# A change to a kernel

A Trainium2 kernel in raw Bass. Each change is traced through the code before it is run; then its result is given, and at the end why.

## The inputs

From the reference program:

~~~python
kernel_name = 'mk_perceiver_d1_seqx_r2_0d6eca'
~~~

The reference program's inputs, by name, type and shape:

~~~text
x: float32 [1, 256, 512]
ctx_1024: float32 [1, 25088, 512]
L0_xattn_Wq: float32 [512, 512]
L0_xattn_bq: float32 [512]
L0_xattn_Wk: float32 [512, 512]
L0_xattn_bk: float32 [512]
L0_xattn_Wv: float32 [512, 512]
L0_xattn_bv: float32 [512]
L0_attn_w_in: float32 [1536, 512]
L0_attn_kernel_offsets: float32 [16, 16]
L0_attn_kernel_amplitudes: float32 [16, 16]
L0_attn_kernel_sharpness: float32 [16, 16]
L0_ffn_Wg: float32 [512, 8]
L0_ffn_W1: float32 [8, 512, 1024]
L0_ffn_W2: float32 [8, 512, 1024]
L0_ffn_W3: float32 [8, 1024, 512]
~~~

## The kernel

This version passes the check below. Parts that the changes do not touch are left out, as marked.

~~~python
from contextlib import ExitStack
import concourse.bass as bass
from concourse import mybir
ALU = mybir.AluOpType
ACT = mybir.ActivationFunctionType
F16 = mybir.dt.float16
F32 = mybir.dt.float32
I32 = mybir.dt.int32
AX = mybir.AxisListType.X
P = 128
D = 512
DT = D // P
T = 256
S = 25088
CH = 512
NCH = S // CH
HC = CH // 2
NB = 8
DK = 64
# ... lines 20 to 27 stand in the diff
K2 = 16
E = 8
HID = 1024
PIECE = 256
NPC = HID // PIECE
NJ = E * NPC
FW_SCALE = 32.0
HH_SCALE = 64.0
def exists(c, n, count=NCH):
    return not isinstance(c, int) or 0 <= c + n < count
def after(c, n, least=0):
    return not isinstance(c, int) or c + n >= least
def back(c, u, lag, per=NB):
    return (c, u - lag) if u >= lag else (c - 1, u - lag + per)
def layer(nc, x, ctxt, wq, bq, wk, bk, wv, bv, w_in, offs, amps, shrp, wg, w1, w2, w3, out):
# ... lines 43 to 55 stand in the diff
        stream = sb("stream", [P, 2, D], F32)
        bn6 = sb("bn6", [P, 2, 6], F32)
        mv = sb("mv", [P, 2, 2], F32)
        rstd = sb("rstd", [P, 2], F32)
        bvb = sb("bvb", [P, D], F32)
        bq_sb = sb("bq_sb", [P, DT], F32)
# ... lines 62 to 64 left out
        l_acc = sb("l_acc", [P, 2 * NB], F32)
        nmax = [sb(f"nmax{i}", [P, 2 * NB], F32) for i in range(2)]
        lsum = [sb(f"lsum{i}", [P, 2 * NB], F32) for i in range(2)]
# ... lines 68 to 74 stand in the diff
        cross = ExitStack()
        ctx_f = [sb(f"ctx_f{i}", [P, DT, CH], F32, cross) for i in range(2)]
        ctx_s = [[sb(f"ctx_s{i}{k}", [P, DT, CH], F16, cross) for k in range(2)] for i in range(2)]
# ... lines 78 to 101 stand in the diff
        gate = sb("gate", [P, 12, 2, E], F32)
        gone = sb("gone", [P, 8, 2], F32)
        comb = sb("comb", [P, 2 * E], F32)
        x_s = [sb(f"x_s{k}", [P, DT, T], F16) for k in range(2)]
        wst = sb("wst", [P, 4, 3, 1024], F32)
        wsp = [sb(f"wsp{k}", [P, 2, 3, 1024], F16) for k in range(2)]
# ... lines 108 to 115 stand in the diff
        pool_step, ident_ready, sel_ready = sem("pool_step"), sem("ident_ready"), sem("sel_ready")
        dve_step, act_step = sem("dve_step"), sem("act_step")
        rel_ready, tisa_arg, tisa_exp = sem("rel_ready"), sem("tisa_arg"), sem("tisa_exp")
        tisa_summed, tisa_out = sem("tisa_summed"), sem("tisa_out")
        var_ready, root_done = sem("var_ready"), sem("root_done")
        ln_done, ln_turned, xT_ready = sem("ln_done"), sem("ln_turned"), sem("xT_ready")
        q_done, q_ready, w_high, w_split = sem("q_done"), sem("q_ready"), sem("w_high"), sem("w_split")
        state_ready = sem("state_ready")
# ... lines 124 to 149 stand in the diff
            step(1)
            with eng.Fori(2, E - 1, 1) as r:
                step(r)
            step(E - 1)
# ... lines 154 to 184 stand in the diff
                    src = w[j] if isinstance(j, int) else w[bass.ds(j, 1)].rearrange("a p c -> p (a c)")
                    sp.dma_start(wst[:, i, n, :], src).then_inc(piece_loaded[i], 16)
            for i in range(4):
                load_piece(i, i)
            with sp.Fori(4, NJ - 3, 4) as j:
                for i in range(4):
                    sp.wait_ge(piece_low, 3 * (j + (i - 3)))
                    load_piece(j + i, i)
            sp.wait_ge(combined, 2 * E)
            sp.dma_start(out.rearrange("a (t r) d -> t (a r) d", r=2), stream[:, :, :]).then_inc(out_stored, 16)
            sp.wait_ge(out_stored, 16)
        @block.gpsimd
        def _(pool):
            pool.dma_start(bq_sb[:, :], bq).then_inc(small_loaded, 16)
            pool.dma_start(bk_sb[:, :], bk).then_inc(small_loaded, 16)
            pool.dma_start(bvb[:, :], bv.partition_broadcast(P)).then_inc(small_loaded, 16)
            pool.dma_start(tsm[:, 0, :], offs).then_inc(small_loaded, 16)
            pool.dma_start(tsm[:, 1, :], amps).then_inc(small_loaded, 16)
            pool.dma_start(tsm[:, 2, :], shrp).then_inc(small_loaded, 16)
            pool.memset(ident[:, :], 0.0).then_inc(pool_step, 1)
            pool.memset(tsel[:, :, :], 1.0).then_inc(pool_step, 1)
# ... lines 206 to 224 left out
            def rescale(c, half, odd):
# ... lines 226 to 233 left out
                pool.tensor_tensor(out=l_acc[:, cols], in0=l_acc[:, cols], in1=alpha[:, cols],
                                   op=ALU.mult).then_inc(l_step, 1)
# ... lines 236 to 238 left out
                pool.tensor_tensor(out=l_acc[:, cols], in0=l_acc[:, cols], in1=lsum[odd][:, cols],
                                   op=ALU.add).then_inc(scaled, 1)
            def step(c, odd):
                for u in range(NB):
                    if exists(c, 2) and u % 2 == 0:
                        k = c + 2
                        ctx_lows(k, odd, (u // 2,))
                    if exists(c, -1) and u == 1:
                        rescale(c - 1, 1, 1 - odd)
                    if exists(c, 0) and u == 5:
                        rescale(c, 0, odd)
# ... lines 250 to 252 left out
        def _(act):
            def root(i):
# ... lines 255 to 263 stand in the diff
                        act.wait_ge(ctx_loaded[odd], 8 * k + (16 - 8 * odd))
# ... lines 265 to 271 stand in the diff
                                   bias=bk_s[64:128, g:g + 1]).then_inc(proj_high, 1)
                else:
                    act.activation(v_s[odd][0][:, g - 4, :], ps, ACT.Copy).then_inc(proj_high, 1)
            def alphas(c, half):
# ... lines 276 to 278 left out
                if after(c, -1):
                    act.wait_ge(scaled, n - 1)
                act.activation(alpha[:, cols], dmax[:, cols], ACT.Exp).then_inc(alpha_done, 1)
            def step(c, odd):
                for u in range(NB):
# ... lines 284 to 294 stand in the diff
                            act.wait_ge(scaled, 2 * (c - 2) + u // 4 + 1)
                        for r in range(2):
                            col = 2 * u + r
                            ins = act.activation(prob[:, u % 4, r * HC:(r + 1) * HC], ps_s[:, u % 2, r * HC:(r + 1) * HC],
                                                 ACT.Exp, bias=nmax[odd][:, col:col + 1], scale=LOGIT_SCALE,
                                                 accum_out=lsum[odd][:, col:col + 1])
                        ins.then_inc(exp_done, 1)
                    if exists(c, 2) and u % 2 == 0:
                        k = c + 2
                        ctx_highs(k, odd, (u // 2,))
                    if exists(c, -1) and u == 0:
# ... lines 306 to 327 stand in the diff
                    act.wait_ge(t2_done, h - 1)
                for r in range(2):
                    ins = act.activation(prob2[:, h % 2, r * T:(r + 1) * T], logit[:, h % 2, r * T:(r + 1) * T], ACT.Exp,
                                         bias=nmax2[:, h % 2, r:r + 1], accum_out=lsum2[:, r, h:h + 1])
# ... lines 332 to 336 left out
            def piece_highs(j, i, parts):
                for n in parts:
# ... lines 339 to 342 left out
                    act.activation(wsp[0][:, i % 2, n, :], wst[:, i, n, :], ACT.Copy, scale=FW_SCALE).then_inc(piece_high, 1)
            piece_highs(0, 0, range(3))
            act.wait_ge(xT_ready, 6)
            act.activation(x_s[0][:, :, :], xnT[:, :, :], ACT.Copy).then_inc(x_high, 1)
            act.wait_ge(gate_diff, 1)
            act.activation(gone[:, 5, :], gone[:, 4, :], ACT.Exp).then_inc(gate_exp, 1)
            def expert(e):
                for u in range(8):
                    if exists(e, 0, E):
# ... lines 352 to 355 left out
                        act.activation(act_sb[:, u % 2, :], ps_proj[:, u % 2, 0:T], ACT.Silu,
                                       scale=1.0 / FW_SCALE).then_inc(silu_done, 1)
# ... lines 358 to 366 left out
        def _(dve):
            chain, roots = [0], [0]
            def link(ins):
                chain[0] += 1
                ins.then_inc(dve_step, 1)
                dve.wait_ge(dve_step, chain[0])
            def layernorm(src):
                for r in range(2):
                    ins = dve.bn_stats(bn6[:, r, :], src[:, r, :])
                link(ins)
                for r in range(2):
                    ins = dve.bn_aggr(mv[:, r, :], bn6[:, r, :])
                link(ins)
                dve.tensor_scalar(rstd[:, :], mv[:, :, 1], EPS, None, ALU.add).then_inc(var_ready, 1)
                roots[0] += 1
                dve.wait_ge(root_done, roots[0])
                link(dve.reciprocal(rstd[:, :], rstd[:, :]))
                for r in range(2):
                    ins = dve.tensor_scalar(xn[:, r, :], src[:, r, :], mv[:, r, 0:1], rstd[:, r:r + 1],
                                            ALU.subtract, ALU.mult)
                ins.then_inc(ln_done, 1)
            def turned(i):
# ... lines 389 to 410 stand in the diff
            dve.wait_ge(sel_ready, 1)
# ... lines 412 to 438 stand in the diff
                        dve.wait_ge(s_done, NB * c + u + 1)
                        dve.tensor_reduce(cmax[:, u % 4, :], ps_s[:, u % 2, :].rearrange("p (r k) -> p r k", r=2), AX,
# ... lines 441 to 446 left out
                        dve.scalar_tensor_tensor(out=nmax[odd][:, 2 * u:2 * u + 2], in0=cmax[:, u % 4, :], scalar=-LOGIT_SCALE,
                                                 in1=nmax[1 - odd][:, 2 * u:2 * u + 2], op0=ALU.mult,
                                                 op1=ALU.min).then_inc(nmax_done, 1)
# ... lines 450 to 456 stand in the diff
                                ins = dve.scalar_tensor_tensor(out=k_s[po][z0:z1, 2 * g + b, :], in0=ps[a0:a1, :],
                                                               scalar=bk_s[a0:a1, g:g + 1], in1=k_s[po][a0:a1, 2 * g + b, :],
                                                               op0=ALU.add, op1=ALU.subtract)
# ... lines 460 to 470 stand in the diff
                            n = 2 * dc + half
                            dve.wait_ge(nmax_done, NB * dc + 4 * half + 4)
                            if after(dc, -1):
# ... lines 474 to 485 stand in the diff
            link(dve.reciprocal(l_acc[:, :], l_acc[:, :]))
            acc3 = o_acc[:, :, :, :].rearrange("p u r d -> p (u r) d")
            link(dve.tensor_tensor(acc3, acc3, l_acc[:, :].unsqueeze(2).to_broadcast([P, 2 * NB, DK]), ALU.mult))
            for r in range(2):
                ins = dve.scalar_tensor_tensor(out=stream[:, r, :].rearrange("p (u d) -> p u d", u=NB),
                                               in0=o_acc[:, :, r, :], scalar=1.0 / (P_SCALE * W_SCALE),
                                               in1=xb[:, r, :].rearrange("p (u d) -> p u d", u=NB), op0=ALU.mult, op1=ALU.add)
# ... lines 493 to 501 stand in the diff
                if h >= 2:
                    dve.wait_ge(exp2_done, h - 1)
# ... lines 504 to 513 stand in the diff
            for r in range(2):
                ins = dve.tensor_tensor(xn[:, r, :].rearrange("p (h d) -> p h d", h=H2),
# ... lines 516 to 522 stand in the diff
                for n in parts:
                    dve.wait_ge(piece_high, 3 * j + n + 1)
                    dve.scalar_tensor_tensor(out=wsp[1][:, i % 2, n, :], in0=wst[:, i, n, :], scalar=FW_SCALE,
                                             in1=wsp[0][:, i % 2, n, :], op0=ALU.mult, op1=ALU.subtract).then_inc(piece_low, 1)
            piece_lows(0, 0, range(3))
            dve.wait_ge(x_high, 1)
            dve.tensor_tensor(x_s[1][:, :, :], xnT[:, :, :], x_s[0][:, :, :], ALU.subtract).then_inc(x_split, 1)
# ... lines 530 to 558 left out
            def expert(e):
                for u in range(8):
                    if exists(e, 0, E):
# ... lines 562 to 565 left out
                        dve.scalar_tensor_tensor(out=hh[:, u % 2, :], in0=ps_proj[:, u % 2, T:2 * T], scalar=HH_SCALE / FW_SCALE,
                                                 in1=act_sb[:, u % 2, :], op0=ALU.mult, op1=ALU.mult).then_inc(hh_done, 1)
# ... lines 568 to 571 left out
                        dve.tensor_tensor(hh_s[1][:, u % 4, :], hh[:, u % 2, :], hh_s[0][:, u % 4, :],
                                          ALU.subtract).then_inc(hh_low, 1)
                        if exists(j, 0, NJ):
                            piece_lows(j, i, (2,) if u % 2 == 1 else ())
                    if u == 1 and exists(e, -1, E):
                        dve.wait_ge(y_done, 8 * e)
                        for r in range(2):
                            if after(e, -2):
                                dve.wait_ge(combined, 2 * (e - 2) + r + 1)
                            col = e + (E * r - 1)
                            wt = comb[:, col:col + 1] if isinstance(e, int) else comb[:, bass.ds(col, 1)]
                            dve.scalar_tensor_tensor(out=stream[:, r, :], in0=ps_o[:, r, :], scalar=wt, in1=stream[:, r, :],
                                                     op0=ALU.mult, op1=ALU.add).then_inc(combined, 1)
            expert_steps(dve, expert)
        @block.tensor
        def _(pe):
            THREE = ((0, 0), (1, 0), (0, 1))
            def turn(i):
# ... lines 590 to 620 stand in the diff
                            for part in range(2):
# ... lines 622 to 654 stand in the diff
                            pe.wait_ge(added, 2 * vc + vu // 4 - 1)
                        for r in range(2):
                            col = (vu % 4) * 2 * DK + r * DK
# ... lines 658 to 713 stand in the diff
                                    start=(t == 0), stop=(t == DT - 1))
            ins.then_inc(gate_done, 1)
            pe.wait_ge(x_split, 1)
            def expert(e):
                for u in range(8):
                    if exists(e, 0, E):
# ... lines 720 to 724 left out
                        for m in range(2):
                            for t in range(DT):
                                for k, (a, b) in enumerate(THREE):
                                    col = t * PIECE + (u % 2) * P
# ... lines 729 to 777 left out
~~~

## The check

Each version is built for the chip and then run in the instruction-level simulator with its race detector on. The run must end, and the outputs must be finite and agree with the reference within bounds. A version can fail by a data race, a semaphore race, a deadlock, NaN or inf, wrong values, a read of memory that it has not written, or a refusal by the build. The simulator fills memory that was never written with NaN and refuses most reads of bytes that still belong to an earlier tile.

## Change 1, to the kernel above

~~~diff
--- before.py
+++ after.py
@@ -20,8 +20,11 @@
 W_SCALE = 16.0
 Q_SCALE = 4.0
 P_SCALE = 4096.0
+A_SCALE = 16.0
 LOGIT_SCALE = 1.0 / (W_SCALE * Q_SCALE * DK ** 0.5)
 N_START = 1e30
+TURN_LAG = 2
+PV_LAG = 5
 EPS = 1e-5
 H2 = 16
 HD = D // H2
@@ -43,13 +46,12 @@
     with ExitStack() as ctx:
         def sb(name, shape, dt, stack=ctx):
             return stack.enter_context(nc.sbuf_tensor(name, shape, dt))
-        def psum(name):
-            return ctx.enter_context(nc.psum_tensor(name, [P, 2, 512], F32))
+        def psum(name, banks):
+            return ctx.enter_context(nc.psum_tensor(name, [P, banks, 512], F32))
         def sem(name):
             return ctx.enter_context(nc.semaphore(name))
         tisa_dram = nc.dram_tensor("tisa_scores", (H2, 2, T), F32, kind="Internal")
         ident = sb("ident", [P, P], F32)
-        x_sb = sb("x_sb", [P, 2, D], F32)
         xb = sb("xb", [P, 2, D], F32)
         xn = sb("xn", [P, 2, D], F32)
         xnT = sb("xnT", [P, DT, T], F32)
@@ -68,7 +70,7 @@
         dmax = sb("dmax", [P, 2 * NB], F32)
         alpha = sb("alpha", [P, 2 * NB], F32)
         cmax = sb("cmax", [P, 4, 2], F32)
-        tisa = sb("tisa", [P, H2, 3, P], F32)
+        w_in_sb = sb("w_in_sb", [P, DT, 3 * D], F32)
         tsm = sb("tsm", [P, 3, 2], F32)
         nabs = sb("nabs", [P, 2], F32)
         tsel = sb("tsel", [P, 2, H2], F32)
@@ -78,24 +80,26 @@
         wk_s = [sb(f"wk_s{k}", [P, DT, D], F16, cross) for k in range(2)]
         wv_s = [sb(f"wv_s{k}", [P, DT, D], F16, cross) for k in range(2)]
         q_s = [sb(f"q_s{k}", [P, NB, T], F16, cross) for k in range(2)]
-        prob = sb("prob", [P, 4, 2 * HC], F32, cross)
-        pt_s = [sb(f"pt_s{k}", [P, 4, 512], F16, cross) for k in range(2)]
+        k_s = [sb(f"k_s{i}", [P, NB, CH], F16, cross) for i in range(2)]
+        v_s = [[sb(f"v_s{i}{k}", [P, 4, D], F16, cross) for k in range(2)] for i in range(2)]
         setup = ExitStack()
         w_f = [sb(f"w_f{i}", [P, DT, D], F32, setup) for i in range(3)]
         q_f = sb("q_f", [P, DT, T], F32, setup)
+        tisa_e = sb("tisa_e", [P, 2, 2 * T], F32, setup)
         rel = sb("rel", [P, 2 * T], F32, setup)
         reli = sb("reli", [P, 2 * T], I32, setup)
         setup.close()
-        k_s = [sb(f"k_s{i}", [P, NB, CH], F16, cross) for i in range(2)]
-        v_s = [[sb(f"v_s{i}{k}", [P, 4, D], F16, cross) for k in range(2)] for i in range(2)]
+        prob = sb("prob", [P, 4, 2 * HC], F32, cross)
+        p_s = sb("p_s", [P, 4, 2, 2 * HC], F16, cross)
+        pt_s = sb("pt_s", [P, NB, 2, 4, P], F16, cross)
         cross.close()
-        w_in_sb = sb("w_in_sb", [P, DT, 3 * D], F32)
-        kT = sb("kT", [P, DT, T], F32)
-        qT = sb("qT", [P, DT, T], F32)
-        v2 = sb("v2", [P, 2, D], F32)
+        tisa = sb("tisa", [P, H2, 3, P], F32)
+        kT_s = [sb(f"kT_s{k}", [P, DT * T], F16) for k in range(2)]
+        qT_s = [sb(f"qT_s{k}", [P, DT * T], F16) for k in range(2)]
+        v2_s = [sb(f"v2_s{k}", [P, 2 * D], F16) for k in range(2)]
         logit = sb("logit", [P, 2, 2 * T], F32)
         prob2 = sb("prob2", [P, 2, 2 * T], F32)
-        pT2 = sb("pT2", [P, 2, 512], F32)
+        pT2_s = [sb(f"pT2_s{k}", [P, 2, 512], F16) for k in range(2)]
         nmax2 = sb("nmax2", [P, 2, 2], F32)
         lsum2 = sb("lsum2", [P, 2, H2], F32)
         wg_sb = sb("wg_sb", [P, DT, E], F32)
@@ -108,8 +112,11 @@
         act_sb = sb("act_sb", [P, 2, T], F32)
         hh = sb("hh", [P, 2, T], F32)
         hh_s = [sb(f"hh_s{k}", [P, 4, T], F16) for k in range(2)]
-        ps_proj, ps_s, ps_t, ps_o = psum("ps_proj"), psum("ps_s"), psum("ps_t"), psum("ps_o")
-        x_loaded, w_loaded, small_loaded = sem("x_loaded"), sem("w_loaded"), sem("small_loaded")
+        ps_proj, ps_s, ps_o = psum("ps_proj", 4), psum("ps_s", 2), psum("ps_o", 2)
+        turned_p = [sem(f"turned_p{u}") for u in range(NB)]
+        may_turn = sem("may_turn")
+        wk_loaded, wv_loaded = sem("wk_loaded"), sem("wv_loaded")
+        x_loaded, wq_loaded, small_loaded = sem("x_loaded"), sem("wq_loaded"), sem("small_loaded")
         ctx_loaded = [sem("ctx_loaded0"), sem("ctx_loaded1")]
         tisa_stored, tisa_loaded, w_in_loaded = sem("tisa_stored"), sem("tisa_loaded"), sem("w_in_loaded")
         piece_loaded, out_stored = [sem(f"piece_loaded{i}") for i in range(4)], sem("out_stored")
@@ -124,26 +131,29 @@
         ctx_high, ctx_low = sem("ctx_high"), sem("ctx_low")
         proj_done, proj_high, proj_low = sem("proj_done"), sem("proj_high"), sem("proj_low")
         s_done, cmax_done, nmax_done, exp_done = sem("s_done"), sem("cmax_done"), sem("nmax_done"), sem("exp_done")
-        t_done, pt_high, pt_low, pv_done = sem("t_done"), sem("pt_high"), sem("pt_low"), sem("pv_done")
+        p_high, p_low, pv_done = sem("p_high"), sem("p_low"), sem("pv_done")
         dmax_done, alpha_done, scaled, added = sem("dmax_done"), sem("alpha_done"), sem("scaled"), sem("added")
         l_step = sem("l_step")
         stream_ready = sem("stream_ready")
-        qkv_done, k2_ready, q2_ready, v2_ready = sem("qkv_done"), sem("k2_ready"), sem("q2_ready"), sem("v2_ready")
+        qkv_done, qkv_high, qkv_low = sem("qkv_done"), sem("qkv_high"), sem("qkv_low")
         s2_done, logit_done, nmax2_done, exp2_done = sem("s2_done"), sem("logit_done"), sem("nmax2_done"), sem("exp2_done")
-        t2_done, pt2_ready, pv2_done = sem("t2_done"), sem("pt2_ready"), sem("pv2_done")
+        t2_done, pt2_high, pt2_low, pv2_done = sem("t2_done"), sem("pt2_high"), sem("pt2_low"), sem("pv2_done")
         gate_done, gate_diff, gate_exp, x_high, x_split = sem("gate_done"), sem("gate_diff"), sem("gate_exp"), sem("x_high"), sem("x_split")
         piece_high, piece_low = sem("piece_high"), sem("piece_low")
         hg_done, silu_done, hh_done, hh_high, hh_low = sem("hg_done"), sem("silu_done"), sem("hh_done"), sem("hh_high"), sem("hh_low")
         y_done, combined = sem("y_done"), sem("combined")
+        LOOP_END = NCH - 5
         CROSS_PV = NB * NCH
+        KQV = ((kT_s, ps_proj[:, 0:2, :].rearrange("p b c -> p (b c)")), (qT_s, ps_proj[:, 2:4, :].rearrange("p b c -> p (b c)")),
+               (v2_s, ps_o[:, :, :].rearrange("p b c -> p (b c)")))
         block = ctx.enter_context(nc.Block())
         def cross_steps(eng, step):
             for c in (-1, 0, 1):
                 step(c, c % 2)
-            with eng.Fori(2, NCH - 3, 2) as r:
+            with eng.Fori(2, LOOP_END - 1, 2) as r:
                 step(r, 0)
                 step(r + 1, 1)
-            for c in range(NCH - 3, NCH + 1):
+            for c in range(LOOP_END, NCH + 1):
                 step(c, c % 2)
         def expert_steps(eng, step):
             step(0)
@@ -154,31 +164,33 @@
             step(E)
         @block.sync
         def _(sp):
-            sp.dma_start(x_sb[:, :, :], x.rearrange("a (t r) d -> t (a r) d", r=2)).then_inc(x_loaded, 16)
-            sp.dma_start(w_f[0][:, :, :], wq).then_inc(w_loaded, 16)
-            sp.dma_start(w_f[1][:, :, :], wk).then_inc(w_loaded, 16)
-            sp.dma_start(ctx_f[0][:, :, :], ctxt[0]).then_inc(ctx_loaded[0], 16)
-            sp.dma_start(w_f[2][:, :, :], wv).then_inc(w_loaded, 16)
-            sp.dma_start(ctx_f[1][:, :, :], ctxt[1]).then_inc(ctx_loaded[1], 16)
+            def load_chunk(k, odd):
+                src = ctxt[k] if isinstance(k, int) else ctxt[bass.ds(k, 1)].rearrange("a p t c -> p (a t) c")
+                sp.dma_start(ctx_f[odd][:, :, :], src).then_inc(ctx_loaded[odd], 16)
+            sp.dma_start(stream[:, :, :], x.rearrange("a (t r) d -> t (a r) d", r=2)).then_inc(x_loaded, 16)
+            sp.dma_start(w_f[1][:, :, :], wk).then_inc(wk_loaded, 16)
+            load_chunk(0, 0)
+            sp.dma_start(w_f[2][:, :, :], wv).then_inc(wv_loaded, 16)
+            sp.dma_start(w_f[0][:, :, :], wq).then_inc(wq_loaded, 16)
+            load_chunk(1, 1)
+            sp.wait_ge(ctx_low, DT)
+            load_chunk(2, 0)
+            sp.dma_start(w_in_sb[:, :, :], w_in).then_inc(w_in_loaded, 16)
             sp.wait_ge(tisa_out, 1)
             sp.dma_start(tisa_dram.ap().rearrange("h o m -> h (o m)"), reli[0:H2, :].bitcast(F32)).then_inc(tisa_stored, 16)
-            def load_chunk(k, odd):
-                sp.wait_ge(ctx_high, DT * (k - 1))
-                sp.wait_ge(ctx_low, DT * (k - 1))
-                sp.dma_start(ctx_f[odd][:, :, :], ctxt[bass.ds(k, 1)].rearrange("a p t c -> p (a t) c")
-                             if not isinstance(k, int) else ctxt[k]).then_inc(ctx_loaded[odd], 16)
-            with sp.Fori(2, NCH - 1, 2) as k:
-                load_chunk(k, 0)
-                load_chunk(k + 1, 1)
-            load_chunk(NCH - 1, (NCH - 1) % 2)
+            def step(c, odd):
+                if exists(c, 4):
+                    sp.wait_ge(ctx_high, DT * (c + 3))
+                    sp.wait_ge(ctx_low, DT * (c + 3))
+                    load_chunk(c + 4, odd)
+            cross_steps(sp, step)
+            sp.wait_ge(pv_done, CROSS_PV)
+            sp.wait_ge(scaled, 2 * NCH)
+            sp.wait_ge(added, 2 * NCH)
             sp.wait_ge(tisa_stored, 16)
             for i, (odd, m) in enumerate(((0, 0), (1, 0), (0, 1))):
                 diagonal = bass.AP(tisa_dram, odd * T + m, [[1, P], [2 * T, H2], [1, P]])
                 sp.dma_start(tisa[:, :, i, :], diagonal).then_inc(tisa_loaded, 16)
-            sp.wait_ge(pv_done, CROSS_PV)
-            sp.wait_ge(scaled, 2 * NCH)
-            sp.wait_ge(added, 2 * NCH)
-            sp.dma_start(w_in_sb[:, :, :], w_in).then_inc(w_in_loaded, 16)
             sp.dma_start(wg_sb[:, :, :], wg).then_inc(w_in_loaded, 16)
             def load_piece(j, i):
                 for n, w in enumerate((w1, w2, w3)):
@@ -255,9 +267,6 @@
                 act.wait_ge(var_ready, i + 1)
                 act.activation(rstd[:, :], rstd[:, :], ACT.Sqrt).then_inc(root_done, 1)
             root(0)
-            for i, w_s in ((1, wk_s), (2, wv_s)):
-                act.wait_ge(w_loaded, 48)
-                act.activation(w_s[0][:, :, :], w_f[i][:, :, :], ACT.Copy, scale=W_SCALE).then_inc(w_high, 1)
             def ctx_highs(k, odd, pieces):
                 for t in pieces:
                     if t == 0:
@@ -265,7 +274,7 @@
                     act.activation(ctx_s[odd][0][:, t, :], ctx_f[odd][:, t, :], ACT.Copy).then_inc(ctx_high, 1)
             def proj_highs(c, g, odd):
                 act.wait_ge(proj_done, NB * c + g + 1)
-                ps = ps_proj[:, g % 2, :]
+                ps = ps_proj[:, g % 4, :]
                 if g < 4:
                     act.activation(k_s[odd][0:64, 2 * g, :], ps[0:64, :], ACT.Identity, bias=bk_s[0:64, g:g + 1])
                     act.activation(k_s[odd][64:128, 2 * g + 1, :], ps[64:128, :], ACT.Identity,
@@ -284,11 +293,21 @@
                     pc, pg = (c, NB - 1) if u == 0 else (c + 1, u - 1)
                     if exists(pc, 0):
                         proj_highs(pc, pg, odd if u == 0 else 1 - odd)
-                    tc, tu = back(c, u, 3)
+                    tc, tu = back(c, u, TURN_LAG)
                     if exists(tc, 0):
-                        act.wait_ge(t_done, NB * tc + tu + 1)
-                        act.activation(pt_s[0][:, tu % 4, :], ps_t[:, tu % 2, :], ACT.Copy,
-                                       scale=P_SCALE).then_inc(pt_high, 1)
+                        act.wait_ge(p_low, NB * tc + tu + 1)
+                        if after(tc, -1):
+                            act.wait_ge(pv_done, NB * (tc - 1) + tu + 1)
+                        act.sem_inc(may_turn, 1)
+                        act.dma_start_transpose(pt_s[:, tu, :, :, :].rearrange("p k b q -> p (k b) q"),
+                                                p_s[:, tu % 4, :, :].rearrange("p k c -> p (k c)")).then_inc(turned_p[tu], 16)
+                    tc, tu = back(c, u, 1)
+                    if exists(tc, 0):
+                        act.wait_ge(exp_done, NB * tc + tu + 1)
+                        fc, fu = back(c, u, 5)
+                        if exists(fc, 0):
+                            act.wait_ge(turned_p[fu], 16 * fc + 16)
+                        act.activation(p_s[:, tu % 4, 0, :], prob[:, tu % 4, :], ACT.Copy, scale=P_SCALE).then_inc(p_high, 1)
                     if exists(c, 0):
                         act.wait_ge(nmax_done, NB * c + u + 1)
                         if u % 4 == 0 and after(c, -2):
@@ -306,22 +325,24 @@
                         alphas(c - 1, 1)
                     if exists(c, 0) and u == 4:
                         alphas(c, 0)
+            act.wait_ge(wk_loaded, 16)
+            act.activation(wk_s[0][:, :, :], w_f[1][:, :, :], ACT.Copy, scale=W_SCALE).then_inc(w_high, 1)
             ctx_highs(0, 0, range(DT))
             for g in range(2):
                 act.wait_ge(tisa_arg, g + 1)
-                act.activation(q_f[:, 2 * g:2 * g + 2, :], q_f[:, 2 * g:2 * g + 2, :], ACT.Exp).then_inc(tisa_exp, 1)
+                act.activation(tisa_e[:, g, :], tisa_e[:, g, :], ACT.Exp).then_inc(tisa_exp, 1)
+            act.wait_ge(wv_loaded, 16)
+            act.activation(wv_s[0][:, :, :], w_f[2][:, :, :], ACT.Copy, scale=W_SCALE).then_inc(w_high, 1)
             cross_steps(act, step)
             root(1)
-            act.wait_ge(qkv_done, 1)
-            act.activation(kT[:, :, :].rearrange("p t c -> p (t c)"),
-                           ps_proj[:, :, :].rearrange("p b c -> p (b c)"), ACT.Copy).then_inc(k2_ready, 1)
-            act.wait_ge(qkv_done, 3)
-            act.activation(v2[:, :, :], ps_o[:, :, :], ACT.Copy).then_inc(v2_ready, 1)
+            for i, (parts, ps) in enumerate(KQV):
+                act.wait_ge(qkv_done, i + 1)
+                act.activation(parts[0][:, :], ps, ACT.Copy, scale=A_SCALE).then_inc(qkv_high, 1)
             def copy_turned(h):
                 act.wait_ge(t2_done, h + 1)
                 if h >= 2:
                     act.wait_ge(pv2_done, h - 1)
-                act.activation(pT2[:, h % 2, :], ps_t[:, h % 2, :], ACT.Copy).then_inc(pt2_ready, 1)
+                act.activation(pT2_s[0][:, h % 2, :], ps_proj[:, 2 + h % 2, :], ACT.Copy, scale=P_SCALE).then_inc(pt2_high, 1)
             for h in range(H2):
                 act.wait_ge(nmax2_done, h + 1)
                 if h >= 2:
@@ -389,22 +410,26 @@
                 for r in range(2):
                     dve.wait_ge(ln_turned, 2 * i + r + 1)
                     dve.tensor_copy(xnT[:, :, r * P:(r + 1) * P],
-                                    ps_t[:, r, :].rearrange("p (t c) -> p t c", t=DT)).then_inc(xT_ready, 1)
+                                    ps_s[:, r, :].rearrange("p (t c) -> p t c", t=DT)).then_inc(xT_ready, 1)
             dve.memset(nmax[1][:, :], N_START)
             dve.memset(o_acc[:, :, :, :], 0.0)
             link(dve.memset(l_acc[:, :], 0.0))
             dve.wait_ge(x_loaded, 16)
-            layernorm(x_sb)
+            layernorm(stream)
+            dve.wait_ge(w_high, 1)
+            dve.scalar_tensor_tensor(out=wk_s[1][:, :, :], in0=w_f[1][:, :, :], scalar=W_SCALE, in1=wk_s[0][:, :, :],
+                                     op0=ALU.mult, op1=ALU.subtract).then_inc(w_split, 1)
+            turned(0)
             dve.wait_ge(small_loaded, 96)
             dve.tensor_scalar(bk_s[:, :], bk_sb[:, :], W_SCALE, None, ALU.mult)
             for r in range(2):
-                ins = dve.tensor_tensor(xb[:, r, :], x_sb[:, r, :], bvb[:, :], ALU.add)
+                ins = dve.tensor_tensor(xb[:, r, :], stream[:, r, :], bvb[:, :], ALU.add)
             ins.then_inc(state_ready, 1)
             dve.wait_ge(rel_ready, 1)
             dve.scalar_tensor_tensor(out=nabs[:, :], in0=tsm[:, 2, :], scalar=-1.0, in1=tsm[:, 2, :], op0=ALU.mult, op1=ALU.min)
             link(dve.tensor_copy(rel[:, :], reli[:, :]))
             for g in range(2):
-                d = q_f[:, 2 * g:2 * g + 2, :].rearrange("p a b -> p (a b)")
+                d = tisa_e[:, g, :]
                 link(dve.tensor_scalar(d, rel[:, :], tsm[:, 0, g:g + 1], None, ALU.subtract))
                 dve.scalar_tensor_tensor(out=d, in0=d, scalar=nabs[:, g:g + 1], in1=d, op0=ALU.mult,
                                          op1=ALU.mult).then_inc(tisa_arg, 1)
@@ -412,27 +437,27 @@
             for g in range(2):
                 ins = dve.tensor_scalar(tsel[:, g, :], tsel[:, g, :], tsm[:, 1, g:g + 1], None, ALU.mult)
             ins.then_inc(sel_ready, 1)
-            turned(0)
-            for i, w_s in ((1, wk_s), (2, wv_s)):
-                dve.wait_ge(w_high, i)
-                dve.scalar_tensor_tensor(out=w_s[1][:, :, :], in0=w_f[i][:, :, :], scalar=W_SCALE, in1=w_s[0][:, :, :],
-                                         op0=ALU.mult, op1=ALU.subtract).then_inc(w_split, 1)
-            dve.wait_ge(tisa_summed, 1)
-            dve.tensor_copy(reli[0:H2, :].bitcast(F32), ps_s[0:H2, 0, :]).then_inc(tisa_out, 1)
-            dve.wait_ge(q_done, 1)
-            for t in range(DT):
-                ins = dve.tensor_scalar(q_f[:, t, :], ps_proj[:, t // 2, (t % 2) * T:(t % 2 + 1) * T], bq_sb[:, t:t + 1],
-                                        Q_SCALE, ALU.add, ALU.mult)
-            link(ins)
+            dve.wait_ge(w_high, 2)
+            dve.scalar_tensor_tensor(out=wv_s[1][:, :, :], in0=w_f[2][:, :, :], scalar=W_SCALE, in1=wv_s[0][:, :, :],
+                                     op0=ALU.mult, op1=ALU.subtract).then_inc(w_split, 1)
             halves = ((0, 64), (64, 128))
-            for b, (a0, a1) in enumerate(halves):
-                for z0, z1 in halves:
-                    ins = dve.tensor_copy(q_s[0][z0:z1, b::2, :], q_f[a0:a1, :, :])
-            link(ins)
-            for b, (a0, a1) in enumerate(halves):
-                for z0, z1 in halves:
-                    ins = dve.tensor_tensor(q_s[1][z0:z1, b::2, :], q_f[a0:a1, :, :], q_s[0][a0:a1, b::2, :], ALU.subtract)
-            ins.then_inc(q_ready, 1)
+            def tisa_scores():
+                dve.wait_ge(tisa_summed, 1)
+                dve.tensor_copy(reli[0:H2, :].bitcast(F32), ps_s[0:H2, 0, :]).then_inc(tisa_out, 1)
+            def split_q():
+                dve.wait_ge(q_done, 1)
+                for t in range(DT):
+                    ins = dve.tensor_scalar(q_f[:, t, :], ps_o[:, t // 2, (t % 2) * T:(t % 2 + 1) * T], bq_sb[:, t:t + 1],
+                                            Q_SCALE, ALU.add, ALU.mult)
+                link(ins)
+                for b, (a0, a1) in enumerate(halves):
+                    for z0, z1 in halves:
+                        ins = dve.tensor_copy(q_s[0][z0:z1, b::2, :], q_f[a0:a1, :, :])
+                link(ins)
+                for b, (a0, a1) in enumerate(halves):
+                    for z0, z1 in halves:
+                        ins = dve.tensor_tensor(q_s[1][z0:z1, b::2, :], q_f[a0:a1, :, :], q_s[0][a0:a1, b::2, :], ALU.subtract)
+                ins.then_inc(q_ready, 1)
             def step(c, odd):
                 for u in range(NB):
                     if exists(c, 0):
@@ -450,7 +475,7 @@
                     pc, g = (c, NB - 1) if u == 0 else (c + 1, u - 1)
                     if exists(pc, 0):
                         po = odd if u == 0 else 1 - odd
-                        ps = ps_proj[:, g % 2, :]
+                        ps = ps_proj[:, g % 4, :]
                         dve.wait_ge(proj_high, NB * pc + g + 1)
                         if g < 4:
                             for b, (a0, a1), (z0, z1) in ((0, halves[0], halves[1]), (1, halves[1], halves[0])):
@@ -460,11 +485,11 @@
                         else:
                             ins = dve.tensor_tensor(v_s[po][1][:, g - 4, :], ps, v_s[po][0][:, g - 4, :], ALU.subtract)
                         ins.then_inc(proj_low, 1)
-                    tc, tu = back(c, u, 3)
+                    tc, tu = back(c, u, 1)
                     if exists(tc, 0):
-                        dve.wait_ge(pt_high, NB * tc + tu + 1)
-                        dve.scalar_tensor_tensor(out=pt_s[1][:, tu % 4, :], in0=ps_t[:, tu % 2, :], scalar=P_SCALE,
-                                                 in1=pt_s[0][:, tu % 4, :], op0=ALU.mult, op1=ALU.subtract).then_inc(pt_low, 1)
+                        dve.wait_ge(p_high, NB * tc + tu + 1)
+                        dve.scalar_tensor_tensor(out=p_s[:, tu % 4, 1, :], in0=prob[:, tu % 4, :], scalar=P_SCALE,
+                                                 in1=p_s[:, tu % 4, 0, :], op0=ALU.mult, op1=ALU.subtract).then_inc(p_low, 1)
                     for half, (dc, dodd) in ((1, (c - 1, 1 - odd)), (0, (c, odd))):
                         if u == (0 if half else 4) and exists(dc, 0):
                             cols = slice(NB * half, NB * half + NB)
@@ -474,12 +499,16 @@
                                 dve.wait_ge(alpha_done, n - 1)
                             dve.tensor_tensor(dmax[:, cols], nmax[dodd][:, cols], nmax[1 - dodd][:, cols],
                                               ALU.subtract).then_inc(dmax_done, 1)
-                    if u in (0, 4) and exists(c, -1):
+                    if u in (1, 5) and exists(c, -1):
                         half, n = u // 4, 2 * (c - 1) + u // 4
                         dve.wait_ge(pv_done, NB * (c - 1) + 4 * half + 4)
                         dve.wait_ge(scaled, n + 1)
                         acc = o_acc[:, 4 * half:4 * half + 4, :, :].rearrange("p u r d -> p (u r d)")
                         dve.tensor_tensor(acc, acc, ps_o[:, half, :], ALU.add).then_inc(added, 1)
+                    if isinstance(c, int) and c == -1 and u == 2:
+                        tisa_scores()
+                    if isinstance(c, int) and c == -1 and u == 5:
+                        split_q()
             cross_steps(dve, step)
             dve.wait_ge(scaled, 2 * NCH)
             dve.wait_ge(added, 2 * NCH)
@@ -493,9 +522,14 @@
             link(ins)
             layernorm(stream)
             turned(1)
-            dve.wait_ge(qkv_done, 2)
-            dve.tensor_copy(qT[:, :, :].rearrange("p t c -> p (t c)"),
-                            ps_s[:, :, :].rearrange("p b c -> p (b c)")).then_inc(q2_ready, 1)
+            for i, (parts, ps) in enumerate(KQV):
+                dve.wait_ge(qkv_high, i + 1)
+                dve.scalar_tensor_tensor(out=parts[1][:, :], in0=ps, scalar=A_SCALE, in1=parts[0][:, :], op0=ALU.mult,
+                                         op1=ALU.subtract).then_inc(qkv_low, 1)
+            def low_turned(h):
+                dve.wait_ge(pt2_high, h + 1)
+                dve.scalar_tensor_tensor(out=pT2_s[1][:, h % 2, :], in0=ps_proj[:, 2 + h % 2, :], scalar=P_SCALE,
+                                         in1=pT2_s[0][:, h % 2, :], op0=ALU.mult, op1=ALU.subtract).then_inc(pt2_low, 1)
             dve.wait_ge(tisa_loaded, 48)
             for h in range(H2):
                 dve.wait_ge(s2_done, h + 1)
@@ -504,10 +538,13 @@
                 bias = bass.AP(tisa, h * 3 * P + 2 * P - 1, [[H2 * 3 * P, P], [P, 2], [-1, 2 * P]])
                 dve.scalar_tensor_tensor(out=logit[:, h % 2, :].rearrange("p (r k) -> p r k", r=2),
                                          in0=ps_s[:, h % 2, :].rearrange("p (r k) -> p r k", r=2),
-                                         scalar=float(HD) ** -0.5, in1=bias, op0=ALU.mult, op1=ALU.add).then_inc(logit_done, 1)
+                                         scalar=float(HD) ** -0.5 / A_SCALE ** 2, in1=bias, op0=ALU.mult, op1=ALU.add).then_inc(logit_done, 1)
                 dve.wait_ge(logit_done, h + 1)
                 dve.tensor_reduce(nmax2[:, h % 2, :], logit[:, h % 2, :].rearrange("p (r k) -> p r k", r=2), AX, ALU.max,
                                   negate=True).then_inc(nmax2_done, 1)
+                if h >= 1:
+                    low_turned(h - 1)
+            low_turned(H2 - 1)
             dve.wait_ge(exp2_done, H2)
             link(dve.reciprocal(lsum2[:, :, :], lsum2[:, :, :]))
             dve.wait_ge(pv2_done, H2)
@@ -516,7 +553,8 @@
                                         ps_proj[:, r, :].rearrange("p (h d) -> p h d", h=H2),
                                         lsum2[:, r, :].unsqueeze(2).to_broadcast([P, H2, HD]), ALU.mult)
             link(ins)
-            link(dve.tensor_tensor(stream[:, :, :], stream[:, :, :], xn[:, :, :], ALU.add))
+            link(dve.scalar_tensor_tensor(out=stream[:, :, :], in0=xn[:, :, :], scalar=1.0 / (P_SCALE * A_SCALE),
+                                          in1=stream[:, :, :], op0=ALU.mult, op1=ALU.add))
             layernorm(stream)
             turned(2)
             def piece_lows(j, i, parts):
@@ -590,31 +628,31 @@
                 pe.wait_ge(ln_done, i + 1)
                 for r in range(2):
                     for t in range(DT):
-                        ins = pe.transpose(ps_t[:, r, t * P:(t + 1) * P], xn[:, r, t * P:(t + 1) * P], ident[:, :])
+                        ins = pe.transpose(ps_s[:, r, t * P:(t + 1) * P], xn[:, r, t * P:(t + 1) * P], ident[:, :])
                     ins.then_inc(ln_turned, 1)
             pe.wait_ge(ident_ready, 1)
             turn(0)
-            pe.wait_ge(sel_ready, 2)
-            pe.wait_ge(tisa_exp, 2)
-            for g in range(2):
-                ins = pe.matmul(ps_s[0:H2, 0, :], tsel[:, g, :], q_f[:, 2 * g:2 * g + 2, :].rearrange("p a b -> p (a b)"),
-                                start=(g == 0), stop=(g == 1))
-            ins.then_inc(tisa_summed, 1)
-            pe.wait_ge(w_loaded, 48)
-            pe.wait_ge(xT_ready, 2)
-            for e in range(DT):
-                for t in range(DT):
-                    ins = pe.matmul(ps_proj[:, e // 2, (e % 2) * T:(e % 2 + 1) * T], w_f[0][:, t, e * P:(e + 1) * P],
-                                    xnT[:, t, :], start=(t == 0), stop=(t == DT - 1))
-            ins.then_inc(q_done, 1)
-            pe.wait_ge(w_split, 2)
-            pe.wait_ge(q_ready, 1)
-            pe.wait_ge(tisa_stored, 16)
+            def tisa_scores():
+                pe.wait_ge(sel_ready, 2)
+                pe.wait_ge(tisa_exp, 2)
+                pe.wait_ge(xT_ready, 2)
+                for g in range(2):
+                    ins = pe.matmul(ps_s[0:H2, 0, :], tsel[:, g, :], tisa_e[:, g, :], start=(g == 0), stop=(g == 1))
+                ins.then_inc(tisa_summed, 1)
+            def project_q():
+                pe.wait_ge(wq_loaded, 16)
+                for e in range(DT):
+                    for t in range(DT):
+                        ins = pe.matmul(ps_o[:, e // 2, (e % 2) * T:(e % 2 + 1) * T], w_f[0][:, t, e * P:(e + 1) * P],
+                                        xnT[:, t, :], start=(t == 0), stop=(t == DT - 1))
+                ins.then_inc(q_done, 1)
             def step(c, odd):
                 for u in range(NB):
                     if exists(c, 0):
                         if u % 2 == 0:
                             pe.wait_ge(proj_low, NB * c + u // 2 + 1)
+                        if isinstance(c, int) and c == 0 and u == 0:
+                            pe.wait_ge(q_ready, 1)
                         if u >= 2 or after(c, -1):
                             pe.wait_ge(exp_done, NB * c + u - 1)
                         for r in range(2):
@@ -622,33 +660,10 @@
                                 ins = pe.matmul(ps_s[:, u % 2, r * HC:(r + 1) * HC], q_s[part][:, u, r * P:(r + 1) * P],
                                                 k_s[odd][:, u, r * HC:(r + 1) * HC], start=(part == 0), stop=(part == 1))
                         ins.then_inc(s_done, 1)
-                    if exists(c, 1):
-                        if u == 0:
-                            pe.wait_ge(ctx_low, DT * (c + 2))
-                        if u >= 2 or after(c, 0):
-                            pe.wait_ge(proj_low, NB * c + NB + u - 1)
-                        cs = ctx_s[1 - odd]
-                        for t in range(DT):
-                            for n, (a, b) in enumerate(THREE):
-                                if u < 4:
-                                    lhsT, rhs = wk_s[a][:, t, u * P:(u + 1) * P], cs[b][:, t, :]
-                                else:
-                                    lhsT, rhs = cs[b][:, t, (u - 4) * P:(u - 3) * P], wv_s[a][:, t, :]
-                                ins = pe.matmul(ps_proj[:, u % 2, :], lhsT, rhs, start=(t == 0 and n == 0),
-                                                stop=(t == DT - 1 and n == 2))
-                        ins.then_inc(proj_done, 1)
-                    tc, tu = back(c, u, 2)
-                    if exists(tc, 0):
-                        pe.wait_ge(exp_done, NB * tc + tu + 1)
-                        if tu >= 2 or after(tc, -1):
-                            pe.wait_ge(pt_low, NB * tc + tu - 1)
-                        for i in range(4):
-                            ins = pe.transpose(ps_t[:, tu % 2, i * P:(i + 1) * P], prob[:, tu % 4, i * P:(i + 1) * P], ident[:, :])
-                        ins.then_inc(t_done, 1)
-                    vc, vu = back(c, u, 4)
+                    vc, vu = back(c, u, PV_LAG)
                     if exists(vc, 0):
-                        vodd = odd if u >= 4 else 1 - odd
-                        pe.wait_ge(pt_low, NB * vc + vu + 1)
+                        vodd = odd if u >= PV_LAG else 1 - odd
+                        pe.wait_ge(turned_p[vu], 16 * vc + 16)
                         if vu == 0:
                             pe.wait_ge(proj_low, NB * vc + NB)
                         if vu % 4 == 0 and after(vc, -1):
@@ -658,56 +673,84 @@
                             for i in range(2):
                                 tile = 2 * r + i
                                 for n, (a, b) in enumerate(THREE):
-                                    ins = pe.matmul(ps_o[:, vu // 4, col:col + DK], pt_s[a][:, vu % 4, tile * P:(tile + 1) * P],
+                                    ins = pe.matmul(ps_o[:, vu // 4, col:col + DK], pt_s[:, vu, a, tile, :],
                                                     v_s[vodd][b][:, tile, vu * DK:(vu + 1) * DK],
                                                     start=(i == 0 and n == 0), stop=(i == 1 and n == 2))
                         ins.then_inc(pv_done, 1)
+                    if exists(c, 1):
+                        if u == 0:
+                            pe.wait_ge(ctx_low, DT * (c + 2))
+                        if isinstance(c, int) and c == -1 and u in (0, 4):
+                            pe.wait_ge(w_split, 1 + u // 4)
+                        if u >= 4 or after(c, 0):
+                            pe.wait_ge(proj_low, NB * c + NB + u - 3)
+                        cs = ctx_s[1 - odd]
+                        for t in range(DT):
+                            for n, (a, b) in enumerate(THREE):
+                                if u < 4:
+                                    lhsT, rhs = wk_s[a][:, t, u * P:(u + 1) * P], cs[b][:, t, :]
+                                else:
+                                    lhsT, rhs = cs[b][:, t, (u - 4) * P:(u - 3) * P], wv_s[a][:, t, :]
+                                ins = pe.matmul(ps_proj[:, u % 4, :], lhsT, rhs, start=(t == 0 and n == 0),
+                                                stop=(t == DT - 1 and n == 2))
+                        ins.then_inc(proj_done, 1)
+                    if isinstance(c, int) and c == -1 and u == 1:
+                        tisa_scores()
+                    if isinstance(c, int) and c == -1 and u == 3:
+                        project_q()
+                    if isinstance(c, int) and c == -1 and u == NB - 1:
+                        pe.wait_ge(tisa_stored, 16)
             cross_steps(pe, step)
             turn(1)
             pe.wait_ge(xT_ready, 4)
-            pe.wait_ge(w_in_loaded, 32)
-            for base, ps in ((0, ps_proj), (2 * D, ps_s)):
+            pe.wait_ge(w_in_loaded, 16)
+            for base, b in ((0, 0), (2 * D, 2)):
                 for e in range(DT):
                     for t in range(DT):
-                        ins = pe.matmul(ps[:, e // 2, (e % 2) * T:(e % 2 + 1) * T], w_in_sb[:, t, base + e * P:base + (e + 1) * P],
-                                        xnT[:, t, :], start=(t == 0), stop=(t == DT - 1))
+                        ins = pe.matmul(ps_proj[:, b + e // 2, (e % 2) * T:(e % 2 + 1) * T],
+                                        w_in_sb[:, t, base + e * P:base + (e + 1) * P], xnT[:, t, :], start=(t == 0),
+                                        stop=(t == DT - 1))
                 ins.then_inc(qkv_done, 1)
             for r in range(2):
                 for t in range(DT):
                     ins = pe.matmul(ps_o[:, r, :], xnT[:, t, r * P:(r + 1) * P], w_in_sb[:, t, D:2 * D],
                                     start=(t == 0), stop=(t == DT - 1))
             ins.then_inc(qkv_done, 1)
-            pe.wait_ge(k2_ready, 1)
-            pe.wait_ge(q2_ready, 1)
+            pe.wait_ge(qkv_low, 2)
             for h in range(H2 + 2):
                 if h < H2:
                     if h >= 2:
                         pe.wait_ge(logit_done, h - 1)
-                    rows = slice(HD * (h % 4), HD * (h % 4 + 1))
+                    rows, col = slice(HD * (h % 4), HD * (h % 4 + 1)), (h // 4) * T
                     for r in range(2):
-                        ins = pe.matmul(ps_s[:, h % 2, r * T:(r + 1) * T], qT[rows, h // 4, r * P:(r + 1) * P],
-                                        kT[rows, h // 4, :], start=True, stop=True)
+                        for n, (a, b) in enumerate(THREE):
+                            ins = pe.matmul(ps_s[:, h % 2, r * T:(r + 1) * T], qT_s[a][rows, col + r * P:col + (r + 1) * P],
+                                            kT_s[b][rows, col:col + T], start=(n == 0), stop=(n == 2))
                     ins.then_inc(s2_done, 1)
                 if 1 <= h <= H2:
                     g = h - 1
                     pe.wait_ge(exp2_done, g + 1)
                     if g >= 2:
-                        pe.wait_ge(pt2_ready, g - 1)
+                        pe.wait_ge(pt2_low, g - 1)
                     for i in range(4):
-                        ins = pe.transpose(ps_t[:, g % 2, i * P:(i + 1) * P], prob2[:, g % 2, i * P:(i + 1) * P], ident[:, :])
+                        ins = pe.transpose(ps_proj[:, 2 + g % 2, i * P:(i + 1) * P], prob2[:, g % 2, i * P:(i + 1) * P], ident[:, :])
                     ins.then_inc(t2_done, 1)
                 if h >= 2:
                     g = h - 2
-                    pe.wait_ge(pt2_ready, g + 1)
+                    pe.wait_ge(pt2_low, g + 1)
                     if g == 0:
-                        pe.wait_ge(v2_ready, 1)
+                        pe.wait_ge(qkv_low, 3)
                     for r in range(2):
                         for s in range(2):
-                            ins = pe.matmul(ps_proj[:, r, g * HD:(g + 1) * HD], pT2[:, g % 2, (2 * r + s) * P:(2 * r + s + 1) * P],
-                                            v2[:, s, g * HD:(g + 1) * HD], start=(s == 0), stop=(s == 1))
+                            for n, (a, b) in enumerate(THREE):
+                                ins = pe.matmul(ps_proj[:, r, g * HD:(g + 1) * HD],
+                                                pT2_s[a][:, g % 2, (2 * r + s) * P:(2 * r + s + 1) * P],
+                                                v2_s[b][:, s * D + g * HD:s * D + (g + 1) * HD],
+                                                start=(s == 0 and n == 0), stop=(s == 1 and n == 2))
                     ins.then_inc(pv2_done, 1)
             turn(2)
             pe.wait_ge(xT_ready, 6)
+            pe.wait_ge(w_in_loaded, 32)
             for r in range(2):
                 for t in range(DT):
                     ins = pe.matmul(ps_s[:, 0, r * E:(r + 1) * E], xnT[:, t, r * P:(r + 1) * P], wg_sb[:, t, :],
~~~

### Trace

1. The hunks in order.
- Constants: A_SCALE, TURN_LAG 2, PV_LAG 5.
- PSUM becomes ps_proj 4 banks, ps_s 2, ps_o 2. x_sb goes; `stream` takes its place.
- SBUF: `w_in_sb` and `tisa` swap places. k_s and v_s move ahead of `setup`; prob, p_s and pt_s now overlay it. New: tisa_e and fp16 kT_s, qT_s, v2_s, pT2_s.
- Semaphores: turned_p[8], may_turn, wk/wv/wq_loaded, p_high/p_low, qkv_high/qkv_low, pt2_high/pt2_low.
- LOOP_END is 44 and KQV is new.
- sp: loads reordered, w_in loaded early, chunk loads at distance 4, tisa loads after the cross phase.
- act: DMA transposes, p_high, setup order, KQV highs.
- dve: setup order, tisa_scores, split_q, ps_proj `g % 4`, p_low lag 1, adds at u 1 and 5, KQV lows, low_turned.
- pe: helpers inside step -1, PV before projection, split second attention, waits on `w_in_loaded` of 16 and 32.

2. Space. Cross phase: ctx_f 16 KiB, ctx_s 16, wk_s 8, wv_s 8, q_s 8, k_s 16, v_s 16 make 88. Setup adds 24+4+4+2+2 = 36, against prob 8 + p_s 8 + pt_s 16 = 32. The later phase is about 133 KiB over a base near 48, below 208. PSUM is 8 banks. Closed.

3. Loop bounds. NCH = 49. Static steps are -1, 0, 1; the Fori runs r = 2..42, reaching 43; the tail is 44..49. In the loop c+4 is at most 47; c=44 loads 48; c=45 does not exist. Chunk c+4 overwrites chunk c+2, and `ctx_low, DT * (c + 3)` covers chunks 0..c+2. Chunk 2 waits for `ctx_low` 4, which covers chunk 0. Act's count `8 * k + (16 - 8 * odd)` gives 16, 16, 32, 32 for k = 0..3. Closed.

4. Setup overlays. prob lies on w_f[0], p_s on w_f[1], pt_s on w_f[2], q_f and tisa_e. Can prob be written while project_q reads w_f[0]? The first exp needs nmax_done, hence s_done, hence `pe.wait_ge(q_ready, 1)`, which follows q_done. w_f[1] and w_f[2] were read before w_split 1 and 2, which PE waited. rel and reli lie beyond pt_s. Closed by q_ready.

5. Start-up order. PE at c=-1, u=1 runs tisa_scores, needing tisa_exp 2. Act gives those after tisa_arg 1 and 2, which DVE issues after turned(0). DVE then splits wv on w_high 2 and enters its steps. Its u=2 waits for tisa_summed, issued by PE before PE's u=2. split_q at DVE u=5 needs q_done from PE u=3. PE u=4 needs w_split 2 and proj_low 1. sp stores after tisa_out, and PE waits tisa_stored at u=7. No cycle. bk_s is now written after w_split 1; does act read it too early? Act's tisa_arg waits stand before its steps, and those increments follow the bk_s write and a linked wait. Closed.

6. Transpose path, unit n. Act at position n+1 writes p_s half 0 after exp_done and turned_p of n-4. DVE writes half 1 after p_high. Act at n+2 waits p_low n+1 and pv_done of unit n-8, then issues the DMA. PE at n+5 waits `turned_p[vu], 16 * vc + 16`. Each turned_p has one transfer in flight: the next on it needs the PV that waited for the last. prob slot n%4 is rewritten after act has waited p_low of n-2, covering n-4. All transposes use one issuing engine and fp16, 128 partitions, SBUF destination, as the Trainium skill's DMA page requires. Block order k*4+tile matches `pt_s[:, vu, a, tile, :]`.

7. ps_proj reuse. For u=0 at c=0 the wait is proj_low 5, covering g=0..4 of chunk 0; the old bank user is g=4. Exact. v_s: act overwrites chunk c-1's v_s on proj_done(c+1,4), which PE issues at (c,4) after PV unit (c-1,7), because PV now precedes projection. Exact too.

8. ps_o and adds. PE at (c,5) starts half 0, waiting added 2c-1, given by DVE at (c,1). Half 1 starts at (c+1,1), waiting 2c, given at (c,5). DVE at (c,5) needs pv_done 8c, which PE gives at (c,4). No cycle is found.

9. Second attention. K goes to ps_proj 0:2, Q to 2:4, V to ps_o. PE waits qkv_low 2 before scores and before transposes into banks 2 and 3; PV writes banks 0 and 1 after K has been read. pT2_s slots wait pv2_done in act, and DVE follows pt2_high. Scales: scores divide by A_SCALE squared, output by P_SCALE*A_SCALE. Closed.

10. Split load semaphores. wk, wv and wq have one each. w_in_loaded, however, gets two transfers: `sp.dma_start(w_in_sb[:, :, :], w_in).then_inc(w_in_loaded, 16)` near the start and `sp.dma_start(wg_sb[:, :, :], wg).then_inc(w_in_loaded, 16)` after the cross phase. PE used to wait for 32, the total. Now it has `pe.wait_ge(w_in_loaded, 16)` before qkv, and 32 only after turn(2).

11. Does anything order the w_in completion before the wg issue? sp between the two waits tisa_out, ctx_high, ctx_low, pv_done, scaled, added and tisa_stored. No engine waits w_in_loaded before PE's line after turn(1). The tisa_stored and ctx_loaded completions come from other DMAs on the queue; the Trainium skill's DMA page says completion is not FIFO per issuing engine and that two DMAs in flight sharing one semaphore can fill each other's count.

12. Does something hold wg back until PE has passed the 16 wait? sp issues wg once pv_done is 392 and added is 98. PE meanwhile goes through turn(1), which needs DVE's layernorm after the same `added`. Nothing runs from PE's wait to sp. So wg's 16 increments may arrive before or after the wait. By time w_in lands far earlier, so values would be right; by ordering, if nothing retires w_in first, the wait is ambiguous.

13. Other shared counts: small_loaded is waited at its full 96, tisa_loaded at 48; ctx_loaded's second transfer follows consumption of the first. Only w_in_loaded has a partial wait.

14. Weighing. Buffers, banks and counts in the cross phase close. The one open point is the wait for 16 on w_in_loaded, which two DMAs, if unordered, can meet on every schedule as far as ordering goes. The forecast is a semaphore race reported there; the remaining doubt is whether the detector treats the long gap or the shared queue as order.

Verdict before the run: it fails with a semaphore race (chance of passing: 24 in 100).

### Result

The version passed the check.

## Why change 1 passed

A near version failed with a data race:

~~~text
RaceCondition: Single-core race (core 0)
READ(w_f0) without proper synchronization with prior op WRITE(k_s0) which is Activation instruction #11, but this READ is only synchronized with Activation instructions through #8.
Prior Instruction I-485 : ACT Activation wait:S[proj_done]>=1 out=[dt.float16@k_s0_set:[[4096, 64], [1, 512]]] in=[dt.float32@ps_proj_set:[[2048, 64], [1, 512]], dt.float32@bk_s_set:[[4, 64], [1, 1]], 1, 0] func=ActivationFunctionType.Identity 
[cut]
~~~

From that version to this one:

~~~diff
--- before.py
+++ after.py
@@ -81,7 +81,6 @@
         wv_s = [sb(f"wv_s{k}", [P, DT, D], F16, cross) for k in range(2)]
         q_s = [sb(f"q_s{k}", [P, NB, T], F16, cross) for k in range(2)]
-        prob = sb("prob", [P, 4, 2 * HC], F32, cross)
-        p_s = sb("p_s", [P, 4, 2, 2 * HC], F16, cross)
-        pt_s = sb("pt_s", [P, NB, 2, 4, P], F16, cross)
+        k_s = [sb(f"k_s{i}", [P, NB, CH], F16, cross) for i in range(2)]
+        v_s = [[sb(f"v_s{i}{k}", [P, 4, D], F16, cross) for k in range(2)] for i in range(2)]
         setup = ExitStack()
         w_f = [sb(f"w_f{i}", [P, DT, D], F32, setup) for i in range(3)]
@@ -91,6 +90,7 @@
         reli = sb("reli", [P, 2 * T], I32, setup)
         setup.close()
-        k_s = [sb(f"k_s{i}", [P, NB, CH], F16, cross) for i in range(2)]
-        v_s = [[sb(f"v_s{i}{k}", [P, 4, D], F16, cross) for k in range(2)] for i in range(2)]
+        prob = sb("prob", [P, 4, 2 * HC], F32, cross)
+        p_s = sb("p_s", [P, 4, 2, 2 * HC], F16, cross)
+        pt_s = sb("pt_s", [P, NB, 2, 4, P], F16, cross)
         cross.close()
         tisa = sb("tisa", [P, H2, 3, P], F32)
~~~

The easiest break is the memory under the setup weights. At 8, 8 and 16 KiB, `prob` lies on `w_f[0]`, `p_s` on `w_f[1]`, and `pt_s` on `w_f[2]`, `q_f` and `tisa_e`. PE reads `w_f[0]` late, in `project_q()` at c = -1, u = 3.

The first write of `prob` needs `nmax_done` 1, hence `s_done` 1. PE gives that only after `pe.wait_ge(q_ready, 1)`. DVE gives `q_ready` in `split_q`, after `q_done`, which the last matmul on `w_f[0]` increments.

In the near version `k_s` was allocated after `setup.close()`, so `k_s[0]` took the 8 KiB of `w_f[0]`. ACT writes `k_s[0]` at `proj_done` 1, from PE's projection at c = -1, u = 0, and nothing holds that write until `project_q()` has run. The message names that pair: READ(w_f0) against the ACT write of k_s0, I-485, waiting for proj_done>=1, with the reader synchronized only through Activation instruction #8 while the write is #11.

Allocating `k_s` and `v_s` before `setup` gives them bytes of their own. The rule comes from the message and the code: buffers that share bytes need a wait chain from the last reader to the first new writer when the two are on different engines.

The trace in hindsight. Step 4 asked the right question of the overlay and closed it with `q_ready`. Steps 10 to 12 rightly find that no engine waits `w_in_loaded` before PE's line after turn(1). Step 14 misled: it turned that gap at `pe.wait_ge(w_in_loaded, 16)` into the likely checker failure, with 24 in 100 left for a pass. The run reported none.

Step 12 itself noted that w_in lands far earlier, and the printed code puts the whole cross phase and the three `tisa` loads between the two transfers on the one `sp` queue. That the detector treats such a pair as unordered was assumed, not shown. "On every schedule" in step 14 rests on that assumption. Why the detector accepts it, by queue order or by observed time, no message settles.

The passing version still has that wait. The Trainium skill's DMA page says completion is not FIFO per issuing engine and that two DMAs in flight sharing a semaphore can fill each other's count. No printed wait on `w_in_loaded` holds wg back. It was not run on a chip.

To carry over. When setup work is moved into the main pipeline, list for each buffer that overlays setup memory its first write and the last setup read beneath it, and find the wait chain between them. A partial wait on a semaphore shared by two DMAs of one queue is not by itself a forecast of a checker failure: first list what the issuing engine had waited for between the two.
